# A change to a kernel

A Trainium2 kernel in raw Bass. Each change is traced through the code before it is run; then its result is given, and at the end why.

## The inputs

The reference program's inputs, by name, type and shape:

~~~text
x: float32 [32, 64, 1024]
itok_B_0_15: int32 [32]
L0_cond_weights: float32 [16, 64, 64]
L0_ffn_w_gate: float32 [8, 341, 128]
L0_ffn_w_up: float32 [8, 341, 128]
L0_ffn_w_down: float32 [8, 128, 341]
~~~

## The kernel

This version passes the check below. Parts that the changes do not touch are left out, as marked.

~~~python
import itertools
from contextlib import ExitStack
import concourse.bass as bass
from concourse import mybir
ALU = mybir.AluOpType
ACT = mybir.ActivationFunctionType
F32 = mybir.dt.float32
F16 = mybir.dt.float16
BF16 = mybir.dt.bfloat16
I32 = mybir.dt.int32
AX = mybir.AxisListType
P = 128
TOK = 256
SUB = TOK // P
TRIPLES = [(1, 2, 3), (1, 4, 5), (1, 7, 6), (2, 4, 6), (2, 5, 7), (3, 4, 7), (3, 6, 5)]
GAM = (1, -1, 1, 1)
TAU = (-1, 1, -1, -1)
G2 = (-1, 1)
# ... lines 19 to 37 left out
def plan():
    e = octonion_signs()
    part, q, pr, r = {}, {}, {}, {}
    for K in range(4):
# ... lines 42 to 65 left out
    for K in range(4):
        for h in range(2):
            total = {}
            def add(w, f, i):
                for j, s in w:
                    total[j, i] = total.get((j, i), 0) + s * f
# ... lines 72 to 85 left out
def down_plan():
    e = octonion_signs()
    corr = {}
    for h in range(2):
        for v in range(2):
            for K in range(4):
                for p in range(4):
# ... lines 93 to 95 left out
                    if given != e[K + 4 * h][p + 4 * v]:
                        assert (h, v, p) not in corr
                        corr[h, v, p] = (K, weight((j + 4 * (h ^ v), 8 * e[K + 4 * h][p + 4 * v])))
            assert sorted(corr[h, v, p][0] for p in range(4)) == [0, 1, 2, 3]
    return corr
def build(nc, x, cond, cond_w, w_gate, w_up, w_down, out, count):
    NB, C, D = x.shape
    NQ = w_gate.shape[1]
    NT = NB * C // TOK
    BPT = TOK // C
    assert D == 8 * P and 2 * C == P and w_gate.shape == w_up.shape == w_down.shape == (P, NQ, 8, P)
    CHUNKS = [(K, w) for w in range(NQ) for K in range(4)]
    NC = len(CHUNKS)
# ... lines 109 to 114 stand in the diff
    Y_AFTER = {1: 0, 2: 1, 4: 2, 5: 3}
    NORM_AFTER = 7
    Y_AT_FIRST = {(1, 1): 0, (2, 1): 1, (3, 0): 2, (3, 1): 3}
    NORM_AT_FIRST = (4, 1)
    TERN_AFTER = {1: (1, 1), 3: (0, 2), 5: (1, 2)}
# ... lines 120 to 128 left out
    wq, wpr, wr = plan()
    corr = down_plan()
    def both(j, a, b):
        return weight((j, a), (j + 4, b))
    order = [both(j, 1, 1) for j in range(4)] + [both(j, 1, -1) for j in range(4)]
    order += [both(j, -1, -1) for j in range(1, 4)] + [both(j, -1, 1) for j in range(1, 4)]
    order += [weight((1, 1), (4, 1)), weight((6, 1), (7, 1)), weight((1, -1), (4, 1)), weight((6, 1), (7, -1))]
    order += [weight((4, 1)), weight((7, 1)), weight((4, -1))]
    slots = {w: n for n, w in enumerate(order)}
    assert set(slots) == {w[0] for w in [*wr.values(), *wpr.values()]} | set(wq.values())
    NSLOT = len(slots)
    NBUILD = 8
    xr = x.rearrange("b c t -> (b c) t")
    outr = out.rearrange("b c t -> (b c) t")
    with ExitStack() as ctx:
        def sb(name, shape, dt):
# ... lines 145 to 151 stand in the diff
        y_f = sb("y_f", [P, NOP, TOK], F32)
        y_sq = sb("y_sq", [P, 8, TOK], BF16)
        h_op = sb("h_op", [P, NC, 2, 2, TOK], F16)
        z_op = sb("z_op", [P, NR, 2, 4, TOK], F16)
        h_f = sb("h_f", [P, NC, 2, TOK], F32)
        h_pairs = sb("h_pairs", [P, 2, 2, TOK], F32)
        z_f = sb("z_f", [P, 4, TOK], F32)
        x_in = sb("x_in", [P, SUB, D], F32)
        o_sb = sb("o_sb", [P, SUB, D], F32)
        cond_bd = sb("cond_bd", [P, SUB, P], F32)
# ... lines 162 to 170 stand in the diff
        idx_sb = sb("idx_sb", [1, NB], I32)
        small = sb("small", [P, 64], F32)
        ps = ctx.enter_context(nc.psum_tensor("ps", [P, 8, 512], F32))
        h_op_f32 = h_op[:].rearrange("p a b c t -> p (a b c t)").bitcast(F32)
        z_op_f16 = z_op[:].rearrange("p a b c t -> p (a b c t)")
        raw_n = 8 * P
        def of_window(ap, n):
            return ap[:, n * raw_n:(n + 1) * raw_n].rearrange("p (j o) -> p j o", j=8)
        raw = [[of_window(h_op_f32, 2 * w + m) for w in range(NQ)] for m in range(2)]
        tern = [[of_window(z_op_f16, 2 * w + m) for w in range(NQ)] for m in range(2)]
        raw_down_at = z_op_f16[:, 2 * NQ * raw_n:].bitcast(F32)
        raw_down = [of_window(raw_down_at, w) for w in range(NQ)]
# ... lines 183 to 189 left out
        scale = [col(7), col(8), col(9)]
# ... lines 191 to 209 left out
        def gate_scale(T):
            return of_tile(T, 7)
        def up_scale(T):
            return of_tile(T, 8)
        def down_scale(T):
            return of_tile(T, 9)
        Q_BANK, Y_BANK = 6, 7
        def bank_r(s, m):
            return ps[:, 3 * s + m, :].rearrange("p (h t) -> p h t", h=2)
        def bank_pr(s):
            return ps[:, 3 * s + 2, :].rearrange("p (m t) -> p m t", m=2)
        bank_q = ps[:, Q_BANK, :].rearrange("p (m t) -> p m t", m=2)
# ... lines 222 to 227 stand in the diff
        bank_mix = ps[:, Y_BANK, :].rearrange("p (r o) -> p r o", r=4)
        def down_banks(s):
            return {"c0": ps[:, 3 * s, :].rearrange("p (k o) -> p k o", k=4),
                    "c1": ps[:, 3 * s + 1, :].rearrange("p (k o) -> p k o", k=4),
                    "u0": ps[:, 3 * s + 2, :].rearrange("p (r h o) -> p r h o", r=2, h=2),
                    "u1": ps[:, Q_BANK + s, :].rearrange("p (r h o) -> p r h o", r=2, h=2)}
        gate_loaded = [sem(f"gate_loaded_{w}") for w in range(NQ)]
        up_loaded = [sem(f"up_loaded_{w}") for w in range(NQ)]
# ... lines 236 to 239 left out
        residual_loaded = [sem(f"residual_loaded_{s}") for s in range(SUB)]
        out_stored = [sem(f"out_stored_{s}") for s in range(SUB)]
        ones_set = sem("ones_set")
        ident_set = sem("ident_set")
# ... lines 244 to 252 left out
        slots_built = [sem("gate_slots_built"), sem("up_slots_built")]
# ... lines 254 to 261 left out
        scales_set = sem("scales_set")
        y_hi_ready = sem("y_hi_ready")
        y_ready = sem("y_ready")
        q_done = sem("q_done")
        q_copied = sem("q_copied")
        pr_done = sem("pr_done")
        gate_done = sem("gate_done")
        up_done = sem("up_done")
        p_ready = sem("p_ready")
        g_ready = sem("g_ready")
# ... lines 272 to 277 stand in the diff
        pairs_ready = sem("pairs_ready")
        z_ready = sem("z_ready")
        pairs_ready_dve = sem("pairs_ready_dve")
        z_ready_dve = sem("z_ready_dve")
        z_hi_ready = sem("z_hi_ready")
        z_lo_ready = sem("z_lo_ready")
        down_c_done = sem("down_c_done")
        down_u_done = sem("down_u_done")
        ud_ready = sem("ud_ready")
# ... lines 287 to 289 left out
        o_mixed = sem("o_mixed")
        o_ready = sem("o_ready")
        NS = 10
        z_dve = h_f[:, NC - 4:NC, 1, :]
        def last_rounds(T):
# ... lines 295 to 303 stand in the diff
                    (slice(a, a + 1), signs[a]) for a in range(2)]
# ... lines 305 to 312 stand in the diff
            for r in range(4):
                r1, r0 = divmod(r, 2)
                terms = []
                for a in range(2):
                    first = 4 * (h ^ v) + 2 * a
                    sign = f[2 * a] * (1, parity(r1))[a]
                    other = parity(r0) if f[2 * a] == f[2 * a + 1] else -parity(r0)
                    terms += [(first, sign), (first + 1, sign * other)]
                mixes[h, v, r] = sorted(terms, key=lambda t: -t[1])
        MIXES = [(w, h, v) for w in range(NQ) for h, v in F_SIGN]
        assert len(MIXES) == len(MIX_AT)
        wd_last = ps[:, 0:2, :].rearrange("p k (r h o) -> p k r h o", r=2, h=2)
        def last_back(dve, r0):
            o = o_sb[:, 1, :].rearrange("p (h a b o) -> p h a b o", h=2, a=2, b=2)
            terms = wd_last[:, :, r0]
# ... lines 328 to 330 left out
            sign = parity(r0)
# ... lines 332 to 335 left out
        def back_to_outputs(eng, s, r0):
            o = o_sb[:, s, :].rearrange("p (h a b o) -> p h a b o", h=2, a=2, b=2)
            for h in range(2):
                for k0 in range(2):
# ... lines 340 to 342 left out
                    for k1, sign in k1_runs:
                        dst = o[:, h, k1, k0, :]
# ... lines 345 to 361 left out
        def _(sp):
# ... lines 363 to 370 left out
            def rows(T, s):
                return slice(T * TOK + s * P, T * TOK + (s + 1) * P)
            def load_residual(T, s):
                if T > 0:
                    sp.wait_ge(out_stored[s], 16 * T)
                sp.dma_start(o_sb[:, s, :], xr[rows(T, s), :]).then_inc(residual_loaded[s], 16)
            def store(T, s):
                sp.wait_ge(o_ready, SUB * T + s + 1)
                sp.dma_start(outr[rows(T, s), :], o_sb[:, s, :]).then_inc(out_stored[s], 16)
# ... lines 380 to 385 left out
            for w in range(NQ):
                sp.dma_start(raw[1][w], w_up[:, w]).then_inc(up_loaded[w], 16)
# ... lines 388 to 391 left out
            sp.wait_ge(down_c_ready, len(corr))
# ... lines 393 to 402 left out
            store(NT - 1, 0)
            for h in range(2):
                cols = slice(h * D // 2, (h + 1) * D // 2)
                sp.wait_ge(c_added, SUB * NT + h)
                sp.dma_start(outr[rows(NT - 1, 1), cols], o_sb[:, 1, cols]).then_inc(out_stored[1], 16)
            for s in range(SUB):
                sp.wait_ge(out_stored[s], 16 * (NT + s))
        @block.gpsimd
        def _(pool):
            pool.memset(ones[:], 1.0).then_inc(ones_set, 1)
            pool.memset(cond_bd[:], 0.0).then_inc(cond_zeroed, 1)
# ... lines 414 to 421 stand in the diff
                return pool.tensor_tensor(dst, a, b, ALU.add if sign > 0 else ALU.subtract)
            def sum_y(T):
                pool.wait_ge(y_copied, 4 * T + 4)
                if T > 0:
                    pool.wait_ge(y_ready, NY * T)
                for lo, hi in ((0, 1), (1, 2), (2, 4)):
                    signed_add(y_f[:, 8 + lo:8 + hi], y_f[:, lo:hi], y_f[:, 4 + lo:4 + hi], TAU[lo]
                               ).then_inc(y_summed, 1)
                pool.wait_ge(y_summed, 5 * T + 3)
                for b in range(2):
                    signed_add(y_f[:, 12 + b], y_f[:, 8 + 2 * b], y_f[:, 9 + 2 * b], T2[b]
                               ).then_inc(y_summed, 1)
            assert TAU[2] == TAU[3]
            def round_of_z(T, k):
                n = (NR - 1) * T + k
                pool.wait_ge(h_copied, NC * T + 4 * (k // 2) + 4)
                if n > 0:
                    pool.wait_ge(z_ready, n)
                pair_up(signed_add, k, h_pairs).then_inc(pairs_ready, 1)
                pool.wait_ge(pairs_ready, n + 1)
                if k > 0:
# ... lines 443 to 450 stand in the diff
                if T > 0:
                    for s in range(SUB):
                        back(pool, T - 1, s)
                if T == 0:
                    pool.wait_ge(slots_built[1], NQ * NBUILD)
# ... lines 456 to 468 left out
        def _(act):
            def copy_y(T, r):
# ... lines 471 to 473 left out
                act.activation(y_f[:, 2 * r:2 * r + 2, :], bank_y(T, r), ACT.Copy).then_inc(y_copied, 1)
# ... lines 475 to 477 left out
            def y_hi(T):
                act.wait_ge(scales_set, NS * T + 5)
                if T > 0:
                    act.wait_ge(pr_done, NC * T)
                    act.wait_ge(up_done, NC * T)
                for i, ops in enumerate(Y_PIECES):
                    if i == NY - 1:
                        act.wait_ge(y_summed, 5 * T + 5)
                    act.activation(y_op[:, ops, 0, :], y_f[:, ops], ACT.Copy, scale=y_up(T)
# ... lines 487 to 504 stand in the diff
                else:
                    act.wait_ge(z_ready, (NR - 1) * T + k + 1)
                if T == 0 and k % 2 == 0:
                    for m in range(2):
# ... lines 509 to 515 stand in the diff
                if (c, half) in Y_AT_FIRST:
                    copy_y(1, Y_AT_FIRST[c, half])
            def chunk(T, c):
                n, u, s = NC * T + c, NU * T + c // 2, c % 2
                if s == 0:
# ... lines 521 to 533 stand in the diff
                n = SUB * T + s
                act.wait_ge(down_u_done, n + 1)
                act.wait_ge(scales_set, NS * (T + 1))
                if T > 0:
                    act.wait_ge(wd_ready, n - 1)
                act.activation(ud_sb[:, s], down_banks(s)["u1"], ACT.Copy, scale=down_scale(T)).then_inc(ud_ready, 1)
            def mix_out(i):
                w, h, v = MIXES[i]
                act.wait_ge(down_mixed, i + 1)
                act.activation(down_u[:, w, v, :, h, :], bank_mix, ACT.Copy).then_inc(down_u_ready, 1)
            def sum_abs(n, src, size, dst):
                if n > 0:
                    act.wait_ge(abs_summed, n)
                act.activation(junk[:, 0:size], src, ACT.Abs, accum_out=dst).then_inc(abs_summed, 1)
# ... lines 548 to 550 left out
            for w in range(NQ):
                act.dma_start(raw[0][w], w_gate[:, w]).then_inc(gate_loaded[w], 16)
# ... lines 553 to 556 left out
            act.wait_ge(ones_set, 1)
# ... lines 558 to 569 left out
            for T in range(NT):
                for c in range(NC):
                    chunk(T, c)
                    if T == 0 and c in CORR_AFTER:
                        act.wait_ge(tern_ready[2], NQ)
                        i = per_chunk * CORR_AFTER.index(c)
                        for (h, v, p), (_, ((j, eight),)) in corr_list[i:i + per_chunk]:
                            act.activation(down_c[:, :, v, p, h, :], tern_down[:, :, j, :], ACT.Copy,
                                           scale=float(eight)).then_inc(down_c_ready, 1)
# ... lines 579 to 591 left out
        def _(dve):
            def signed_add(dst, a, b, sign):
                return dve.tensor_tensor(dst, a, b, ALU.add if sign > 0 else ALU.subtract)
            def scales(m):
                dve.wait_ge(totals_ready, m + 1)
                src = totals(m)
                if m < 2:
                    dve.tensor_reduce(total[m], src, AX.X, ALU.add).then_inc(total_ready, 1)
                    dve.wait_ge(total_ready, m + 1)
                    src = total[m]
                for dst, f in ((scale[m], 1.0), (half[m], 0.5), (minus_half[m], -0.5)):
                    dve.tensor_scalar(dst, src, f / count, None, ALU.mult).then_inc(scale_ready, 1)
            def scales_of_ffn():
                dve.wait_ge(scale_ready, 6)
                dve.tensor_scalar(bound_scale, scale[0], scale[1], float(D), ALU.mult, ALU.mult).then_inc(
                    fixed_scales, 1)
                dve.tensor_scalar(up_top, scale[1], TOP_H, None, ALU.mult).then_inc(fixed_scales, 1)
            def scale_of_down():
                dve.wait_ge(scale_ready, 9)
                dve.tensor_scalar(down_top, scale[2], 0.25 / TOP_H, None, ALU.mult).then_inc(fixed_scales, 1)
            def ternary(m, w, dst, src, n):
                dve.wait_ge(scale_ready, 3 * (m + 1))
                dve.tensor_scalar(dst, src, minus_half[m], None, ALU.is_lt).then_inc(compared, 1)
                dve.wait_ge(compared, n + 1)
# ... lines 616 to 624 stand in the diff
                signed_add(to(14, 2), t[:, 4:7:2], t[:, 1:8:6], 1).then_inc(built, 1)
                signed_add(to(16, 2), t[:, 4:7:2], t[:, 1:8:6], -1).then_inc(built, 1)
                dve.tensor_scalar(to(18, 2), t[:, 4:8:3], 1.0, None, ALU.mult).then_inc(built, 1)
                dve.tensor_scalar(to(20, 1), t[:, 4:5], -1.0, None, ALU.mult).then_inc(built, 1)
                dve.wait_ge(built, NBUILD * w + 2)
                dve.tensor_scalar(to(8, 3), to(1, 3), -1.0, None, ALU.mult).then_inc(built, 1)
                dve.tensor_scalar(to(11, 3), to(5, 3), -1.0, None, ALU.mult).then_inc(built, 1)
# ... lines 632 to 635 left out
            def y_scales(T):
                n = NS * T
                dve.wait_ge(norm_done, T + 1)
                dve.tensor_reduce(y_norm2(T), bank_norm, AX.X, ALU.max).then_inc(scales_set, 1)
                dve.wait_ge(scales_set, n + 1)
                dve.tensor_scalar(y_pow(T).bitcast(I32), y_norm2(T).bitcast(I32), 1, 0x7F800000,
                                  ALU.logical_shift_right, ALU.bitwise_and).then_inc(scales_set, 1)
                dve.wait_ge(scales_set, n + 2)
                dve.tensor_scalar(y_down(T), y_pow(T), SQRT_SHIFT / TOP_Y, 2.0 ** -64, ALU.mult, ALU.max
                                  ).then_inc(scales_set, 1)
                dve.wait_ge(scales_set, n + 3)
                dve.reciprocal(y_up(T), y_down(T)).then_inc(scales_set, 1)
                dve.tensor_scalar(gate_scale(T), y_down(T), scale[0], None, ALU.mult).then_inc(scales_set, 1)
            def h_scales(T):
                n = NS * T
                dve.wait_ge(fixed_scales, 2)
                dve.tensor_scalar(h_bound(T), y_norm2(T), bound_scale, 2.0 ** -100, ALU.mult, ALU.max
                                  ).then_inc(scales_set, 1)
                dve.wait_ge(scales_set, n + 6)
                dve.tensor_scalar(h_pow(T).bitcast(I32), h_bound(T).bitcast(I32), 0x7F800000, None, ALU.bitwise_and
                                  ).then_inc(scales_set, 1)
                dve.wait_ge(scales_set, n + 7)
                dve.reciprocal(h_up(T), h_pow(T)).then_inc(scales_set, 1)
                dve.wait_ge(scales_set, n + 8)
                dve.tensor_scalar(up_scale(T), y_down(T), up_top, h_up(T), ALU.mult, ALU.mult
                                  ).then_inc(scales_set, 1)
            def scale_down(T):
                dve.wait_ge(fixed_scales, 3)
                dve.tensor_scalar(down_scale(T), h_pow(T), down_top, None, ALU.mult).then_inc(scales_set, 1)
            def y_lo(T, pieces=range(NY)):
                dve.wait_ge(scales_set, NS * T + 5)
                for i in pieces:
                    ops = Y_PIECES[i]
                    dve.wait_ge(y_hi_ready, NY * T + i + 1)
                    dve.scalar_tensor_tensor(out=y_op[:, ops, 1, :], in0=y_f[:, ops], scalar=y_up(T),
# ... lines 671 to 698 stand in the diff
                dve.wait_ge(pr_done, n + 1)
                if n > 0:
                    dve.wait_ge(u_ready, n)
                if T > 0 and c == 0:
                    dve.wait_ge(z_ready_dve, T)
                signed_add(p_sb, bank_pr(s), q_sb[:], G2[K // 2] if K % 2 else 1).then_inc(p_ready, 1)
                if c > 0:
                    h_lo(T, c - 1)
                dve.wait_ge(p_ready, n + 1)
                dve.wait_ge(gate_done, n + 1)
                add_p(bank_r(s, 0), bank_r(s, 0), 0, K).then_inc(g_ready, 1)
                dve.wait_ge(up_done, n + 1)
                if n > 0:
                    dve.wait_ge(h_ready, n)
                add_p(u_sb[:], bank_r(s, 1), 1, K).then_inc(u_ready, 1)
                if c == 0:
                    dve.wait_ge(scales_set, NS * T + 9)
                dve.wait_ge(silu_ready, n + 1)
                dve.wait_ge(u_ready, n + 1)
                dve.scalar_tensor_tensor(out=bank_r(s, 0), in0=u_sb[:], scalar=up_scale(T), in1=bank_r(s, 0),
                                         op0=ALU.mult, op1=ALU.mult).then_inc(h_ready, 1)
            def add_down(T, s, halves=(0, 1)):
                n = SUB * T + s
                dve.wait_ge(scales_set, NS * (T + 1))
                dve.wait_ge(residual_loaded[s], 16 * (T + 1))
                dve.wait_ge(down_c_done, n + 1 + (halves[0] if T == NT - 1 else 0))
# ... lines 725 to 729 left out
            def mix_down(T, s):
                n = SUB * T + s
                dve.wait_ge(down_u_done, n + 1)
                dve.wait_ge(ud_ready, n + 1)
                if T > 0:
                    dve.wait_ge(o_ready, n - 1)
                at_end = T == NT - 1 and s == 1
                if at_end:
                    dve.wait_ge(c_added, n)
                for k1 in range(2):
                    dst = wd_last[:, k1] if at_end else wd_sb[:, s, k1]
                    last = dve.scalar_tensor_tensor(out=dst, in0=down_banks(s)["u0"],
                                                    scalar=down_scale(T), in1=ud_sb[:, s], op0=ALU.mult,
                                                    op1=ALU.subtract if k1 else ALU.add)
# ... lines 744 to 750 stand in the diff
            y_scales(0)
            dve.wait_ge(up_loaded[NQ - 1], 16)
            dve.tensor_reduce(abs_sum[1][:, NQ - 1:NQ], raw[1][NQ - 1].rearrange("p j o -> p (j o)"), AX.X, ALU.add,
                              apply_absolute_value=True).then_inc(abs_summed_dve, 1)
            scales(1)
# ... lines 756 to 762 left out
            for T in range(NT):
                for c in range(NC):
# ... lines 765 to 769 left out
                    if T == 0:
# ... lines 771 to 774 left out
                        if c in DOWN_AFTER:
                            w = DOWN_AFTER[c]
                            ternary(2, w, tern_down[:, w], raw_down[w], next(n_tern))
                    if T == 0 and c == SCALES_AFTER_FIRST:
                        scales_of_tile(1)
                    z_after = Z_LO_AFTER if T > 0 else Z_LO_AFTER_FIRST
                    if c in z_after:
# ... lines 782 to 787 stand in the diff
                    z_lo(T, k, len(Z_LO_AFTER) + i)
                if T + 1 < NT:
                    y_lo(T + 1)
                if T + 1 < NT:
                    for s in range(SUB):
                        add_down(T, s)
                    for s in range(SUB):
                        mix_down(T, s)
            T = NT - 1
# ... lines 797 to 799 left out
            dve.wait_ge(residual_loaded[1], 16 * NT)
            dve.wait_ge(wd_ready, SUB * NT)
# ... lines 802 to 808 left out
        def _(pe):
            def sum_abs(m):
                pe.wait_ge(abs_summed, (NQ, 2 * NQ - 1, 2 * NQ)[m])
# ... lines 812 to 814 left out
            def mix(i):
                w, h, v = MIXES[i]
                pe.wait_ge(tern_ready[2], w + 1)
                if i == 0:
                    pe.wait_ge(ident_set, 2)
                    pe.wait_ge(scales_set, NS + 1)
                else:
                    pe.wait_ge(down_u_ready, i)
                for r in range(4):
                    for t, (j, sign) in enumerate(mixes[h, v, r]):
                        mm = pe.matmul(bank_mix[:, r, :], (ident if sign > 0 else minus_ident)[:], tern_down[:, w, j, :],
                                       start=(r == 0 and t == 0), stop=(t == 3), skip_group_check=True)
                mm.then_inc(down_mixed, 1)
            def y_round(T, r):
# ... lines 829 to 831 left out
                if T > 0:
                    pe.wait_ge(y_squared, 4 * T + r)
                    if r == 0:
                        pe.wait_ge(scales_set, NS * (T - 1) + 1)
                        if T > 1:
                            pe.wait_ge(ud_ready, SUB * (T - 1))
# ... lines 838 to 841 left out
                for i in range(2):
                    for s in range(SUB):
                        f = P * (2 * r + i)
                        mm = pe.matmul(bank_y(T, r)[:, i, P * s:P * s + P], x_in[:, s, f:f + P], cond_bd[:, s, :],
                                       start=True, stop=True)
                mm.then_inc(y_done, 1)
            def row_norms(T):
                pe.wait_ge(y_squared, 4 * T + 4)
                for i in range(8):
                    mm = pe.matmul(bank_norm, ones_bf[:], y_sq[:, i, :], start=(i == 0), stop=(i == 7))
                mm.then_inc(norm_done, 1)
            def group(dst, m, terms):
                for i, (slot, q, op) in enumerate(terms):
                    for e in range(2):
# ... lines 856 to 861 stand in the diff
                if u > 0:
                    pe.wait_ge(q_copied, u)
                if T > 0 and c == 0:
                    pe.wait_ge(ud_ready, SUB * (T - 1) + 1)
                for m in range(2):
                    mm = group(bank_q[:, m], m, [(slots[wq[K // 2, b]], q, 12 + b) for b in range(2)])
                mm.then_inc(q_done, 1)
            def shared(T, c):
                K, q = CHUNKS[c]
                n, s = NC * T + c, c % 2
                if n >= 2:
                    pe.wait_ge(p_ready, n - 1)
                if T > 0 and c < 2:
                    pe.wait_ge(wd_ready, SUB * (T - 1) + c + 1)
                for m in range(2):
                    mm = group(bank_pr(s)[:, m], m, [(slots[wpr[K, b][0]], q, 8 + wpr[K, b][1]) for b in range(2)])
                mm.then_inc(pr_done, 1)
            def own(T, c):
                K, q = CHUNKS[c]
                n, s = NC * T + c, c % 2
                if T > 0 and c < 2:
                    pe.wait_ge(c_added, SUB * (T - 1) + c + 1)
                for m in range(2):
                    if n >= 2:
                        if m == 0:
                            pe.wait_ge(h_lo_ready, n - 1)
                            pe.wait_ge(h_copied, n - 1)
                        else:
                            pe.wait_ge(u_ready, n - 1)
                    if T == 0 and c % 4 == 0:
                        pe.wait_ge(slots_built[m], NBUILD * (q + 1))
                    for h in range(2):
                        mm = group(bank_r(s, m)[:, h], m, [(slots[wr[h, K, p][0]], q, wr[h, K, p][1])
# ... lines 895 to 900 stand in the diff
                    pe.wait_ge(y_ready, NY * T + 3)
                    shared_pair(T, c)
                    shared(T, c)
                    return
                if T == 0 and c % 4 == 0:
                    for m in range(2):
                        pe.wait_ge(slots_built[m], NBUILD * (c // 4 + 1))
# ... lines 908 to 910 left out
                if T == 0:
                    first_tile_at(c, 0)
                own(T, c)
                if T == 0:
                    first_tile_at(c, 1)
            def first_tile_at(c, half):
                if (c, half) in MIX_AT:
                    mix(MIX_AT.index((c, half)))
                if (c, half) in Y_AT_FIRST:
                    y_round(1, Y_AT_FIRST[c, half])
                if (c, half) == NORM_AT_FIRST:
                    row_norms(1)
            def down_c_of(w, halves=(0, 1)):
                for p in range(4):
# ... lines 925 to 936 stand in the diff
                begun = set() if first else set(names)
                ends = {bank: i for i, (bank, *_) in enumerate(products)}
                for i, (bank, place, operand, weights) in enumerate(products):
                    mm = pe.matmul(banks[bank][:, place], operand[:, P * s:P * s + P], weights,
                                   start=(bank not in begun), stop=(last and i == ends[bank]), skip_group_check=True)
                    begun.add(bank)
# ... lines 943 to 958 stand in the diff
                for w in range(2):
                    down_part(1, down_u_of(w), w == 0, False, ("u0", "u1"))
                down_part(0, down_c_of(2), False, True).then_inc(down_c_done, 1)
                pe.wait_ge(z_lo_ready, n + NR)
                down_part(0, down_u_of(2), False, True).then_inc(down_u_done, 1)
                down_part(1, down_u_of(2), False, True).then_inc(down_u_done, 1)
                for h in range(2):
                    for w in range(NQ):
                        mm = down_part(1, down_c_of(w, (h,)), w == 0, w == NQ - 1, (f"c{h}",))
                    mm.then_inc(down_c_done, 1)
            def down(T):
                n = SUB * T
                done = NC * (T + 1)
                if T == 0:
                    pe.wait_ge(down_c_ready, len(corr))
                    pe.wait_ge(down_u_ready, len(MIXES))
                for s in range(SUB):
                    down_banks_free(T, s)
                    if s == 0:
                        pe.wait_ge(q_copied, NU * (T + 1))
                    else:
# ... lines 980 to 985 stand in the diff
                for s in range(SUB):
                    down_part(s, down_c_of(2), False, True).then_inc(down_c_done, 1)
                pe.wait_ge(z_lo_ready, NR * (T + 1))
                for s in range(SUB):
                    down_part(s, down_u_of(2), False, True).then_inc(down_u_done, 1)
            pe.wait_ge(ones_set, 4)
# ... lines 992 to 998 left out
            for T in range(NT):
                for c in range(NC):
                    if T == 0 and c == 1:
                        pe.wait_ge(scale_ready, 6)
                        pe.wait_ge(scales_set, 1)
# ... lines 1004 to 1015 left out
def kernel(**inputs):
# ... lines 1017 to 1026 left out
    count = inputs["L0_ffn_w_gate"].size
# ... lines 1028 to 1041 left out
~~~

## The check

Each version is built for the chip and then run in the instruction-level simulator with its race detector on. The run must end, and the outputs must be finite and agree with the reference within bounds. A version can fail by a data race, a semaphore race, a deadlock, NaN or inf, wrong values, a read of memory that it has not written, or a refusal by the build. The simulator fills memory that was never written with NaN and refuses most reads of bytes that still belong to an earlier tile.

## Change 1, to the kernel above

~~~diff
--- before.py
+++ after.py
@@ -109,6 +109,9 @@
     NU = NC // 2
     NR = 2 * NQ
     NOP = 14
+    THIRD, LAST = NQ - 1, count // 8 // P - (NQ - 1) * P
+    ROWS = (P, P, LAST)
+    C3 = 4 * THIRD
     TOP_Y = float(2 ** 14)
     TOP_H = float(2 ** 14)
     SQRT_SHIFT = float(2 ** 64)
@@ -145,7 +148,8 @@
             return ctx.enter_context(nc.sbuf_tensor(name, shape, dt))
         def sem(name):
             return ctx.enter_context(nc.semaphore(name))
-        table = [sb("gate_table", [P, NSLOT, NQ, P], F16), sb("up_table", [P, NSLOT, NQ, P], F16)]
+        table = [sb("gate_table", [P, NSLOT, THIRD, P], F16), sb("up_table", [P, NSLOT, THIRD, P], F16)]
+        third_table = sb("third_table", [P, NSLOT, 2, LAST], F16)
         down_u = sb("down_u", [P, NQ, 2, 4, 2, P], F16)
         down_c = sb("down_c", [P, NQ, 2, 4, 2, P], F16)
         y_op = sb("y_op", [P, NOP, 2, TOK], F16)
@@ -162,9 +166,11 @@
         q_sb = sb("q_sb", [P, 2, TOK], F32)
         pu_sb = sb("pu_sb", [P, 2, 2, TOK], F32)
         p_sb, u_sb = pu_sb[:, 0], pu_sb[:, 1]
+        odd_gu_sb = sb("odd_gu_sb", [P, 2 * SUB, 2, LAST], F32)
         ud_sb = sb("ud_sb", [P, SUB, 2, 2, P], F32)
         wd_sb = sb("wd_sb", [P, SUB, 2, 2, 2, P], F32)
         ident = sb("ident", [P, P], F16)
+        ident_f32 = sb("ident_f32", [P, P], F32)
         ones = sb("ones", [P, P], F32)
         minus_ident = sb("minus_ident", [P, P], F16)
         ones_bf = sb("ones_bf", [P, P], BF16)
@@ -222,6 +228,23 @@
         def bank_y(T, r):
             n = [Y_BANK, 0, 1, 2][r] if T == 0 else Y_BANK
             return ps[:, n, :].rearrange("p (i t) -> p i t", i=2)
+        W3 = 2 * LAST
+        def bank_own3(c, s):
+            return ps[:, 3 * (c % 2) + 1 + s, 0:2 * W3].rearrange("p (h r) -> p h r", h=2)
+        def bank_pr3(c):
+            return ps[:, 3 * (c % 2) + 1:3 * (c % 2) + 3, 2 * W3:3 * W3]
+        bank_q3 = ps[:, Q_BANK, 0:SUB * W3].rearrange("p (s r) -> p s r", s=SUB)
+        q3_sb = q_sb[:].rearrange("p m t -> p (m t)")[:, 0:SUB * W3].rearrange("p (s r) -> p s r", s=SUB)
+        pu_flat = pu_sb[:].rearrange("p a m t -> p (a m t)")
+        p3_sb = pu_flat[:, 0:SUB * W3].rearrange("p (s r) -> p s r", s=SUB)
+        even_gu = pu_flat[:, SUB * W3:3 * SUB * W3].rearrange("p (a m r) -> p a m r", a=2 * SUB, m=2)
+        def gu3(c):
+            return odd_gu_sb[:] if c % 2 else even_gu
+        def turned_bank(T, c):
+            n = 3 * (c % 2) if T == 0 or c != NC - 2 else Y_BANK
+            return ps[0:LAST, n, :].rearrange("p (h t) -> p h t", h=2)
+        def h_bank(T, c):
+            return turned_bank(T, c) if c >= C3 else bank_r(c % 2, 0)
         bank_norm = ps[:, Y_BANK, 0:TOK]
         def totals(m):
             return ps[:, Y_BANK, TOK:TOK + 1] if m == 2 else ps[:, 3 + m, 0:NQ]
@@ -272,6 +295,7 @@
         u_ready = sem("u_ready")
         silu_ready = sem("silu_ready")
         h_ready = sem("h_ready")
+        h_turned = sem("h_turned")
         h_hi_ready = sem("h_hi_ready")
         h_copied = sem("h_copied")
         h_lo_ready = sem("h_lo_ready")
@@ -295,9 +319,10 @@
             ks = range(len(Z_LO_AFTER), NR)
             return ks if T + 1 < NT else ks[::-1]
         def z_of(k):
-            return z_dve if k == NR - 1 else z_f[:]
+            return (z_dve if k == NR - 1 else z_f)[0:ROWS[k // 2]]
         def pair_up(add, k, pairs):
             w, v = divmod(k, 2)
+            n_rows = ROWS[w]
             for r0 in range(2):
                 signs = [KAPPA[2 * a + 1 + 4 * v] * parity(r0) for a in range(2)]
                 a_runs = [(slice(0, 2), signs[0])] if signs[0] == signs[1] else [
@@ -305,8 +330,8 @@
                 for a, sign in a_runs:
                     c = 4 * w + 2 * a.start
                     n = a.stop - a.start
-                    op = add(pairs[:, a, r0, :], h_f[:, c:c + 2 * n - 1:2, v, :],
-                             h_f[:, c + 1:c + 2 * n:2, v, :], sign)
+                    op = add(pairs[0:n_rows, a, r0, :], h_f[0:n_rows, c:c + 2 * n - 1:2, v, :],
+                             h_f[0:n_rows, c + 1:c + 2 * n:2, v, :], sign)
             return op
         mixes = {}
         for (h, v), f in F_SIGN.items():
@@ -414,8 +439,9 @@
             pool.memset(ones_bf[:], 1.0).then_inc(ones_set, 1)
             pool.memset(ident[:], 0.0).then_inc(ones_set, 1)
             pool.memset(minus_ident[:], 0.0).then_inc(ones_set, 1)
-            pool.wait_ge(ones_set, 4)
-            for dst, value in ((ident, 1.0), (minus_ident, -1.0)):
+            pool.memset(ident_f32[:], 0.0).then_inc(ones_set, 1)
+            pool.wait_ge(ones_set, 5)
+            for dst, value in ((ident, 1.0), (minus_ident, -1.0), (ident_f32, 1.0)):
                 pool.affine_select(out=dst[:], in_=dst[:], compare_op=ALU.not_equal, fill=value, base=0,
                                    pattern=[[-1, P]], channel_multiplier=1).then_inc(ident_set, 1)
             def signed_add(dst, a, b, sign):
@@ -443,8 +469,9 @@
                     pool.wait_ge(z_lo_ready, NR * T + k)
                 elif T > 0:
                     pool.wait_ge(z_lo_ready, NR * T)
-                signed_add(z_f[:, 0:2], h_pairs[:, 0], h_pairs[:, 1], 1)
-                signed_add(z_f[:, 2:4], h_pairs[:, 0], h_pairs[:, 1], -1).then_inc(z_ready, 1)
+                z, pairs = z_of(k), h_pairs[0:ROWS[k // 2]]
+                signed_add(z[:, 0:2], pairs[:, 0], pairs[:, 1], 1)
+                signed_add(z[:, 2:4], pairs[:, 0], pairs[:, 1], -1).then_inc(z_ready, 1)
             pool.wait_ge(slots_built[0], NBUILD)
             sum_y(0)
             for T in range(NT):
@@ -487,18 +514,22 @@
                                    ).then_inc(y_hi_ready, 1)
             def split_h(T, c):
                 n, s = NC * T + c, c % 2
-                act.wait_ge(h_ready, n + 1)
+                if c >= C3:
+                    act.wait_ge(h_turned, 4 * T + c - C3 + 1)
+                else:
+                    act.wait_ge(h_ready, n + 1)
                 if T > 0 and c == 0:
                     act.wait_ge(down_u_done, SUB * T)
                 if T == 0 and c % 4 == 0:
                     act.wait_ge(tern_ready[0], c // 4 + 1)
                     act.wait_ge(tern_ready[1], c // 4 + 1)
-                act.activation(h_op[:, c, :, 0, :], bank_r(s, 0), ACT.Copy).then_inc(h_hi_ready, 1)
+                rows = slice(0, ROWS[c // 4])
+                act.activation(h_op[rows, c, :, 0, :], h_bank(T, c), ACT.Copy).then_inc(h_hi_ready, 1)
                 if T > 0 and c % 4 == 0:
                     act.wait_ge(pairs_ready, (NR - 1) * (T - 1) + min(2 * (c // 4) + 2, NR - 1))
                     if c == NC - 4:
                         act.wait_ge(z_lo_ready, NR * T)
-                act.activation(h_f[:, c], bank_r(s, 0), ACT.Copy).then_inc(h_copied, 1)
+                act.activation(h_f[rows, c], h_bank(T, c), ACT.Copy).then_inc(h_copied, 1)
             def z_hi(T, k):
                 if k == NR - 1:
                     act.wait_ge(z_ready_dve, T + 1)
@@ -509,7 +540,7 @@
                         act.wait_ge(slots_built[m], NBUILD * min(NQ, k + 2))
                     if k > 0:
                         act.wait_ge(tern_ready[2], NQ)
-                act.activation(z_op[:, k, 0], z_of(k), ACT.Copy).then_inc(z_hi_ready, 1)
+                act.activation(z_op[0:ROWS[k // 2], k, 0], z_of(k), ACT.Copy).then_inc(z_hi_ready, 1)
             def first_tile_at(c, half):
                 if (c, half) in MIX_AT:
                     mix_out(MIX_AT.index((c, half)))
@@ -521,13 +552,23 @@
                     act.wait_ge(q_done, u + 1)
                     if n > 0:
                         act.wait_ge(p_ready, n)
-                    act.activation(q_sb[:], bank_q, ACT.Copy).then_inc(q_copied, 1)
-                if c > 0:
+                    if c >= C3:
+                        act.activation(q3_sb, bank_q3, ACT.Copy).then_inc(q_copied, 1)
+                    else:
+                        act.activation(q_sb[:], bank_q, ACT.Copy).then_inc(q_copied, 1)
+                if 0 < c <= C3:
                     split_h(T, c - 1)
                 if T == 0:
                     first_tile_at(c, 0)
                 act.wait_ge(g_ready, n + 1)
-                act.activation(bank_r(s, 0), bank_r(s, 0), ACT.Silu, scale=gate_scale(T)).then_inc(silu_ready, 1)
+                if c >= C3:
+                    act.wait_ge(u_ready, n + 1)
+                    gate = gu3(c)[:, :, 0]
+                    act.activation(gate, gate, ACT.Silu, scale=gate_scale(T)).then_inc(silu_ready, 1)
+                    if c > C3:
+                        split_h(T, c - 1)
+                else:
+                    act.activation(bank_r(s, 0), bank_r(s, 0), ACT.Silu, scale=gate_scale(T)).then_inc(silu_ready, 1)
                 if T == 0:
                     first_tile_at(c, 1)
             def copy_down(T, s):
@@ -616,9 +657,9 @@
                 dve.scalar_tensor_tensor(out=dst, in0=src, scalar=half[m], in1=dst, op0=ALU.is_gt,
                                          op1=ALU.subtract).then_inc(tern_ready[m], 1)
             def build_table(m, w):
-                t, built = tern[m][w], slots_built[m]
+                t, built = tern[m][w][:, :, 0:ROWS[w]], slots_built[m]
                 def to(a, n):
-                    return table[m][:, a:a + n, w, :]
+                    return third_table[:, a:a + n, m, :] if w == THIRD else table[m][:, a:a + n, w, :]
                 dve.wait_ge(tern_ready[m], w + 1)
                 signed_add(to(0, 4), t[:, 0:4], t[:, 4:8], 1).then_inc(built, 1)
                 signed_add(to(4, 4), t[:, 0:4], t[:, 4:8], -1).then_inc(built, 1)
@@ -671,28 +712,66 @@
                                              in1=y_op[:, ops, 0, :], op0=ALU.mult, op1=ALU.subtract
                                              ).then_inc(y_ready, 1)
             def h_lo(T, c):
-                n, s = NC * T + c, c % 2
+                n, rows = NC * T + c, slice(0, ROWS[c // 4])
                 dve.wait_ge(h_hi_ready, n + 1)
                 dve.wait_ge(h_copied, n + 1)
-                dve.tensor_tensor(h_op[:, c, :, 1, :], bank_r(s, 0), h_op[:, c, :, 0, :], ALU.subtract
+                dve.tensor_tensor(h_op[rows, c, :, 1, :], h_bank(T, c), h_op[rows, c, :, 0, :], ALU.subtract
                                   ).then_inc(h_lo_ready, 1)
             def z_lo(T, k, i=None):
                 dve.wait_ge(z_hi_ready, NR * T + (k if i is None else i) + 1)
-                dve.tensor_tensor(z_op[:, k, 1], z_of(k), z_op[:, k, 0], ALU.subtract).then_inc(z_lo_ready, 1)
+                rows = slice(0, ROWS[k // 2])
+                dve.tensor_tensor(z_op[rows, k, 1], z_of(k), z_op[rows, k, 0], ALU.subtract).then_inc(z_lo_ready, 1)
             def last_round_of_z(T):
                 dve.wait_ge(h_copied, NC * (T + 1))
                 dve.wait_ge(h_ready, NC * (T + 1))
                 pair_up(signed_add, NR - 1, pu_sb).then_inc(pairs_ready_dve, 1)
                 dve.wait_ge(pairs_ready_dve, T + 1)
-                signed_add(z_dve[:, 0:2], pu_sb[:, 0], pu_sb[:, 1], 1)
-                signed_add(z_dve[:, 2:4], pu_sb[:, 0], pu_sb[:, 1], -1).then_inc(z_ready_dve, 1)
+                z, pairs = z_of(NR - 1), pu_sb[0:LAST]
+                signed_add(z[:, 0:2], pairs[:, 0], pairs[:, 1], 1)
+                signed_add(z[:, 2:4], pairs[:, 0], pairs[:, 1], -1).then_inc(z_ready_dve, 1)
             def add_p(dst, bank, m, K):
                 pm = p_sb[:, m:m + 1, :]
                 if GAM[K] > 0:
                     return dve.tensor_tensor(dst, bank, pm.broadcast_to([P, 2, TOK]), ALU.add)
                 signed_add(dst[:, 0], bank[:, 0], p_sb[:, m], 1)
                 return signed_add(dst[:, 1], bank[:, 1], p_sb[:, m], -1)
+            def add_p3(c, s, K):
+                dst, own, p = gu3(c), bank_own3(c, s), p3_sb[:, s]
+                both = dst[:, 2 * s:2 * s + 2].rearrange("p h m r -> p h (m r)")
+                if GAM[K] > 0:
+                    return dve.tensor_tensor(both, own, p3_sb[:, s:s + 1].broadcast_to([P, 2, W3]), ALU.add)
+                signed_add(both[:, 0], own[:, 0], p, 1)
+                return signed_add(both[:, 1], own[:, 1], p, -1)
+            def third_chunk(T, c):
+                n, u, K = NC * T + c, NU * T + c // 2, CHUNKS[c][0]
+                dve.wait_ge(q_copied, u + 1)
+                dve.wait_ge(pr_done, n + 1)
+                dve.wait_ge(u_ready, n)
+                if c == C3:
+                    dve.wait_ge(h_ready, n)
+                signed_add(p3_sb, bank_pr3(c), q3_sb, G2[K // 2] if K % 2 else 1).then_inc(p_ready, 1)
+                if c == C3:
+                    h_lo(T, c - 1)
+                if c > C3 + 1:
+                    h_lo(T, c - 2)
+                dve.wait_ge(p_ready, n + 1)
+                if c > C3 + 1:
+                    dve.wait_ge(h_turned, 4 * T + c - C3 - 1)
+                elif T > 0 and c == C3 + 1:
+                    dve.wait_ge(h_turned, 4 * T)
+                dve.wait_ge(gate_done, n + 1)
+                add_p3(c, 0, K).then_inc(g_ready, 1)
+                dve.wait_ge(up_done, n + 1)
+                add_p3(c, 1, K).then_inc(u_ready, 1)
+                dve.wait_ge(u_ready, n + 1)
+                dve.wait_ge(silu_ready, n + 1)
+                gate, up = gu3(c)[:, :, 0], gu3(c)[:, :, 1]
+                dve.scalar_tensor_tensor(out=gate, in0=up, scalar=up_scale(T), in1=gate, op0=ALU.mult, op1=ALU.mult
+                                         ).then_inc(h_ready, 1)
             def chunk(T, c):
+                if c >= C3:
+                    third_chunk(T, c)
+                    return
                 n, u = NC * T + c, NU * T + c // 2
                 K, s = CHUNKS[c][0], c % 2
                 dve.wait_ge(q_copied, u + 1)
@@ -744,7 +823,7 @@
                 last.then_inc(wd_ready, 1)
             n_tern = itertools.count()
             def ternary_of(m, w):
-                ternary(m, w, tern[m][w], raw[m][w], next(n_tern))
+                ternary(m, w, tern[m][w][:, :, 0:ROWS[w]], raw[m][w][:, :, 0:ROWS[w]], next(n_tern))
             scales(0)
             ternary_of(0, 0)
             build_table(0, 0)
@@ -782,6 +861,7 @@
                         z_lo(T, z_after[c])
                     if T > 0 and T + 1 < NT and c == NORM_AFTER + 1:
                         scales_of_tile(T + 1)
+                h_lo(T, NC - 2)
                 h_lo(T, NC - 1)
                 last_round_of_z(T)
                 for i, k in enumerate(last_rounds(T)):
@@ -856,6 +936,62 @@
                         mm = pe.matmul(dst, table[m][:, slot, q, :], y_op[:, op, e, :],
                                        start=(i == 0 and e == 0), stop=(i == len(terms) - 1 and e == 1))
                 return mm
+            def group3(dst, s, terms):
+                for i, (slot, op) in enumerate(terms):
+                    for e in range(2):
+                        mm = pe.matmul(dst, y_op[:, op, e, P * s:P * s + P],
+                                       third_table[:, slot].rearrange("p m r -> p (m r)"),
+                                       start=(i == 0 and e == 0), stop=(i == len(terms) - 1 and e == 1))
+                return mm
+            def third_chunk(T, c):
+                n, u, K = NC * T + c, NU * T + c // 2, CHUNKS[c][0]
+                if T == 0 and c == C3:
+                    for m in range(2):
+                        pe.wait_ge(slots_built[m], NBUILD * NQ)
+                if c % 2 == 0:
+                    pe.wait_ge(q_copied, u)
+                    for s in range(SUB):
+                        mm = group3(bank_q3[:, s], s, [(slots[wq[K // 2, b]], 12 + b) for b in range(2)])
+                    mm.then_inc(q_done, 1)
+                pe.wait_ge(u_ready, n - 1)
+                pe.wait_ge(p_ready, n - 1)
+                for s in range(SUB):
+                    mm = group3(bank_pr3(c)[:, s], s, [(slots[wpr[K, b][0]], 8 + wpr[K, b][1]) for b in range(2)])
+                mm.then_inc(pr_done, 1)
+                if T == 0:
+                    first_tile_at(c, 0)
+                for s in range(SUB):
+                    for h in range(2):
+                        mm = group3(bank_own3(c, s)[:, h], s, [(slots[wr[h, K, p][0]], wr[h, K, p][1])
+                                                               for p in range(4)])
+                    mm.then_inc(up_done if s else gate_done, 1)
+                if T == 0:
+                    first_tile_at(c, 1)
+                if c > C3:
+                    turn(T, c - 1)
+            def turn(T, c):
+                n = NC * T + c
+                if c < NC - 2:
+                    pe.wait_ge(h_lo_ready, n - 1)
+                    pe.wait_ge(h_copied, n - 1)
+                elif c == NC - 2:
+                    if T == 0:
+                        pe.wait_ge(ident_set, 3)
+                        pe.wait_ge(h_lo_ready, n - 1)
+                        pe.wait_ge(h_copied, n - 1)
+                    elif T + 1 < NT:
+                        pe.wait_ge(scales_set, NS * (T + 1) + 1)
+                    else:
+                        pe.wait_ge(ud_ready, SUB * T)
+                else:
+                    pe.wait_ge(h_lo_ready, n - 1)
+                    pe.wait_ge(h_copied, n - 1)
+                pe.wait_ge(h_ready, n + 1)
+                for h in range(2):
+                    for s in range(SUB):
+                        mm = pe.matmul(turned_bank(T, c)[:, h, P * s:P * s + P], gu3(c)[:, 2 * s + h, 0], ident_f32[:],
+                                       start=True, stop=True)
+                mm.then_inc(h_turned, 1)
             def shared_pair(T, c):
                 K, q = CHUNKS[c]
                 u = NU * T + c // 2
@@ -895,6 +1031,9 @@
                                                            for p in range(4)])
                     mm.then_inc(up_done if m else gate_done, 1)
             def gate_up(T, c):
+                if c >= C3:
+                    third_chunk(T, c)
+                    return
                 if c == 0:
                     pe.wait_ge(y_ready, NY * T + 2)
                     own(T, c)
@@ -925,12 +1064,13 @@
                     for v in range(2):
                         for e in range(2):
                             for h in halves:
-                                yield (f"c{h}", corr[h, v, p][0], h_op[:, 4 * w + p, v, e], down_c[:, w, v, p, h])
+                                yield (f"c{h}", corr[h, v, p][0], h_op[0:ROWS[w], 4 * w + p, v, e],
+                                       down_c[0:ROWS[w], w, v, p, h])
             def down_u_of(w):
                 for v in range(2):
                     for e in range(2):
                         for r in range(4):
-                            yield f"u{r // 2}", r % 2, z_op[:, 2 * w + v, e, r], down_u[:, w, v, r]
+                            yield f"u{r // 2}", r % 2, z_op[0:ROWS[w], 2 * w + v, e, r], down_u[0:ROWS[w], w, v, r]
             def down_part(s, products, first, last, names=("c0", "c1", "u0", "u1")):
                 banks = down_banks(s)
                 products = list(products)
@@ -943,16 +1083,18 @@
                 return mm
             def down_banks_free(T, s):
                 done = NC * (T + 1)
-                pe.wait_ge(h_lo_ready, done - 1 + s)
-                pe.wait_ge(h_copied, done - 1 + s)
+                turned = done if s else done - 1 if T == 0 else done - 3
+                pe.wait_ge(h_lo_ready, turned)
+                pe.wait_ge(h_copied, turned)
                 pe.wait_ge(u_ready, done - 1 + s)
-                pe.wait_ge(p_ready, done - 1 + s)
             def last_down(T):
                 n = NR * T
                 down_banks_free(T, 0)
                 pe.wait_ge(q_copied, NU * (T + 1))
                 for w in range(2):
                     down_part(0, down_c_of(w), w == 0, False)
+                    if w == 0:
+                        turn(T, NC - 1)
                     pe.wait_ge(z_lo_ready, n + 2 * w + 2)
                     down_part(0, down_u_of(w), w == 0, False)
                 down_banks_free(T, 1)
@@ -980,6 +1122,8 @@
                         pe.wait_ge(scales_set, NS * (T + 1) + 1)
                     for w in range(2):
                         down_part(s, down_c_of(w), w == 0, False)
+                        if s == 0 and w == 0:
+                            turn(T, NC - 1)
                         pe.wait_ge(z_lo_ready, NR * T + 2 * w + 2)
                         down_part(s, down_u_of(w), w == 0, False)
                 pe.wait_ge(h_lo_ready, done)
~~~

### Trace

1. Hunks in order.
 - Constants THIRD, LAST, ROWS, C3.
 - `table` shrinks to two windows; `third_table` is new.
 - New `odd_gu_sb` and `ident_f32`.
 - New PSUM views `bank_own3`, `bank_pr3`, `bank_q3`, `turned_bank`; SBUF views `p3_sb`, `even_gu`, `q3_sb`.
 - Semaphore `h_turned`.
 - `z_of` and `pair_up` are cut to ROWS.
 - Pool: a fifth `ones_set` memset, a third `affine_select`, and z rounds cut to rows.
 - ACT: `split_h`, `z_hi`, `chunk`.
 - DVE: `build_table`, `h_lo`, `z_lo`, `last_round_of_z`, `add_p3`, `third_chunk`, ternary columns, `h_lo(NC - 2)` after the loop.
 - PE: `group3`, `third_chunk`, `turn`, `gate_up`, down operands cut to rows, `down_banks_free`, and calls of `turn(T, NC - 1)`.

2. Sizes. ROWS has three entries, so NQ = 3, NC = 12, NU = 6, NR = 6, C3 = 8. LAST comes from `count`. `3 * W3` must fit 512 columns, so LAST is at most 85. At 85, W3 = 170, own takes 0:340 and pr takes 340:510. `pu_flat` holds 340 + 680 = 1020 of 1024. NSLOT = 8 + 6 + 4 + 3 = 21. The tables lose 2 × 5376 B and gain 7140 + 2720 + 512 B, so there is no growth at 85.

3. Is the new product laid out consistently? `group3` has stationary y [128, 128 tokens] and moving `third_table[:, slot]` [128, 170], giving [token, (m r)]. `add_p3` writes `dst[:, 2s:2s+2]` as (h, m r), and `turn` reads `gu3(c)[:, 2 * s + h, 0]`, giving [85, 128] per (h, s). Indices agree. `gate_scale` now meets tokens on partitions. The ones matmul puts every token norm on every partition before the max, so the scale is the same on each. Values hold.

4. Are unwritten rows read? `h_op`, `h_f`, `z_op`, `h_pairs` and `z_f` are written on 0:85 for w = 2. `pair_up`, `z_of`, `down_c_of` and `down_u_of` read `0:ROWS[w]`. None is read past 85.

5. Operand rules. `signed_add(p3_sb, bank_pr3(c), q3_sb)` has one PSUM input; `add_p3` has one; `h_lo` has one. The fp32 identity matmul writes fp32 into one bank per call. Legal.

6. `ident_f32`: the fill waits `ones_set` 5 on Pool. `turn(0, 10)` waits `ident_set` 3, but `turn(0, 8)` and `turn(0, 9)` run earlier without it. Could they read unfilled data? `mix(0)` waits only `ident_set` 2. An indirect order exists: the third fill precedes `sum_y(0)` on Pool's queue, and the last y piece waits `y_summed` 5. Queue order alone is not completion for cross-core effects. However, turn 8 needs h chunk 8, and the `z_ready` and `y_summed` increments come from later Pool instructions. Each core finishes its share of one instruction before starting the next, and `y_summed` needs all cores. PE's `y_ready` wait therefore follows the third fill. Closed by that chain.

7. Progress at T = 0. PE chunk 9 runs `turn(8)`: `h_lo_ready` ≥ 7 is met by DVE chunk 7's `h_lo(6)`, and `h_ready` 9 by DVE chunk 8. ACT chunk 9 does silu(9), then `split_h(8)` on `h_turned` 1. DVE chunk 10 does `h_lo(8)`, and its `h_turned` ≥ 1 is met. `turn(9)` waits 8, from `h_lo(7)` in DVE chunk 8. `turn(10)` in PE chunk 11 waits 9, from `h_lo(8)`. DVE then does `h_lo(9)` in chunk 11, and `h_lo(10)`, `h_lo(11)` after the loop. `down_banks_free(0, 0)` waits 11, which `h_lo(10)` gives. `turn(11)` waits 10, then `h_turned` 4 releases the last split. ACT's call of `split_h(T, 11)` is in left-out lines. No cycle is visible.

8. Later tiles. `turn(T, 10)` uses bank 7. For a middle tile it waits `scales_set` of tile T + 1, given by DVE after chunk 8. For the last it waits `ud_ready` 2T, when the earlier u1 in bank 7 has been copied. `down_banks_free` with done − 3 = 9 covers `h_lo(8)` on bank 0, and s = 1 waits for all 12. The removed `p_ready` wait is implied by `u_ready`, whose adds follow `p_ready`.

9. SBUF reuse. `p3_sb` at c = 8 overlaps `p_sb`; `u_ready` n and `h_ready` n guard it. `even_gu` at c = 10 waits for turn 8, `odd_gu_sb` at c = 11 for turn 9, and at c = 9 of later tiles `h_turned` 4T. `last_round_of_z` overwrites `even_gu` after `h_lo(10)`, which follows turn 10. Each is ordered.

10. PSUM banks inside one third chunk, c = 8. `bank_pr3(8)` is `ps[:, 1:3, 340:510]`, banks 1 and 2. `bank_own3(8, 0)` is bank 1, columns 0:340; `bank_own3(8, 1)` is bank 2. PE does `mm.then_inc(pr_done, 1)` and goes on to the own matmuls. Between them stands only `first_tile_at(c, 0)` when T = 0, and the waits before pr are `u_ready` n − 1 and `p_ready` n − 1, about chunk 6. DVE waits `pr_done` n + 1 and then reads `bank_pr3(c)` across banks 1 and 2. Does anything hold PE until that read ends? `p_ready` n + 1 is awaited by DVE itself, not by PE, before own(8).

11. So with T = 0, n = 8, `pr_done` reaches 9, DVE reads banks 1 and 2 on all four quadrants, and PE writes banks 1 and 2 on the same quadrants with nothing between. Bytes are disjoint (340:510 against 0:340), but the Trainium skill's PSUM page says that a TensorE write and a VectorE read in one bank × quadrant collide even at disjoint columns, with wrong data for the reader. The old layout kept pr in bank 3s + 2, apart from `bank_r(s, 0)` and `bank_r(s, 1)`. The old `h_lo` also waits `h_copied`, though it reads no `h_f`; that wait serves to keep two readers out of one bank. The same opening repeats for c = 9 (banks 4, 5), 10 and 11, on every tile.

12. Other banks. `add_p3(c, 0)` reads bank 1 while PE writes bank 2, so these are separate. pr of c + 2 waits for `u_ready`. `bank_q3` waits `q_copied`. Turned banks 0 and 3 are read by ACT, then by DVE after `h_copied`. Only step 10 stays open.

13. Ranking. No deadlock, missing write or wrong index appears in the printed lines. The unordered same-bank access of PE and DVE, first at chunk 8 of tile 0, is the one fault found. It is a bank conflict, not a byte overlap, so a detector that looks only at bytes would let it go by. The forecast is a race on `bank_pr3` against `bank_own3`.

Verdict before the run: it fails with a data race (chance of passing: 39 in 100).

### Result

The version failed with a data race.

~~~text
PsumBankConflict: PSUM bank conflict (core 0): DVE READ(ps) and the earlier PE WRITE(ps) both use PSUM bank 1, partitions 0-31, and nothing orders them: the earlier instruction is PE instruction #515 and engine DVE is only synchronized with PE instructions through #483.
Prior Instruction I-5210 :  PE Matmult out=[dt.float32@ps_set+682:[[4096, 128], [1, 170]]] in=[dt.float16@third_table_set+2210:[[3570, 128], [1, 170]], dt.float16@y_op_set+3840:[[7168, 128], [1, 128]]] start_tensor_calc=False stop_tensor_calc=True tile_size=(128, 128) tile_position=(0, 0)  update:S[gate_done]++1
Current Instruction I-2671 : DVE TensorTensor wait:S[h_ready]>=8 out=[dt.float32@pu_sb_set:[[1024, 128], [1, 340]]] in=[dt.float32@ps_set+852:[[4096, 128], [512, 2], [1, 170]], dt.float32@q_sb_set:[[512, 128], [1, 340]]] op=AluOpType.add  update:S[p_ready]++1
~~~

## Trying a fix

Steps 10 and 11 found this fault. PE instruction #515, whose completion raises `gate_done`, writes 170 columns at offset 682 (bank 1, column 170), while the DVE add raising `p_ready` reads banks 1 and 2 from offset 852 (column 340). PE must await that read before both own groups.

~~~diff
--- before.py
+++ after.py
@@ -962,4 +962,6 @@
                     first_tile_at(c, 0)
                 for s in range(SUB):
+                    if s == 0:
+                        pe.wait_ge(p_ready, n + 1)
                     for h in range(2):
                         mm = group3(bank_own3(c, s)[:, h], s, [(slots[wr[h, K, p][0]], wr[h, K, p][1])
~~~

The wait puts both own groups after the DVE read, in all four third chunks of every tile. It follows `pr_done` and `first_tile_at(c, 0)`, and the printed waits before that read need only earlier PE work, so no cycle is visible. The next `p_ready` increment needs a later `pr_done`, so the count is safe. Left-out loop lines and a later fault hidden by this one, such as the `ident_f32` order, remain the risk. Chance of passing: 77 in 100.

The patched version passed the check.

The run confirms that PE's wait on `p_ready` n + 1 cures the fault on both banks and that the simulator finds nothing later; the patched version was not run on a chip. It gives up the overlap of the own matmuls with the first add. "PE must await that read" is too strict: DVE could instead read bank 1 after `gate_done` and bank 2 after `up_done`.

## Why change 1 failed

The deciding rule is the Trainium skill's PSUM page: two engines in one bank × 32-partition quadrant collide even at disjoint columns. A chip would be harmed if the accesses overlap: that page states wrong data for the reader and status 1004 (not run here).

Before the change pr lay in bank `3 * s + 2`, apart from the own banks, so its reader needed no order against the own matmuls of the same chunk.

The trace in hindsight. The forecast was right, and steps 10 and 11 decided it.

The message settles step 2's open value: `[1, 170]` and the `third_table` stride 3570 = 21 × 170 give LAST 85 and NSLOT 21. It also settles step 13's doubt: the detector looks at banks, not only bytes.

Step 7 rested on left-out lines for `split_h(T, 11)`, and step 6 on the unprinted `Y_PIECES` and `NY`. The patched version's pass shows that the check finds no fault there, and nothing more.

To carry over. When a layout change puts two PSUM products in one bank and the same quadrant, check that each engine's access there is ordered against every access of another engine to that bank × quadrant, not just those to its own columns. For a read against another engine's write, either the read waits for the write or the write waits for the read.
